# Filler matmuls on the tensor engine in the token-routing phase, written to spare columns of the logits bank

A Trainium2 kernel in raw Bass, reviewed for correctness before it was run.

## The reference

~~~python
import numpy as np
import jax
import jax.numpy as jnp
def _softmax(x, axis=-1):
    return jax.nn.softmax(x, axis=axis)
def _gelu(x):
    return jax.nn.gelu(x, approximate=True)
def _silu(x):
    return jax.nn.silu(x)
def _sigmoid(x):
    return jax.nn.sigmoid(x)
def _layernorm(x, axis=-1, eps=1e-05):
    m = jnp.mean(x, axis=axis, keepdims=True)
    v = jnp.var(x, axis=axis, keepdims=True)
    return (x - m) / jnp.sqrt(v + eps)
def _scatter_add(tgt, idx, src, axis=0):
    return tgt.at[idx].add(src)
def _segment_sum(src, seg, n):
    return jax.ops.segment_sum(src, seg, n)
kernel_name = 'mk_gnn_ffn_d1_gnn_r64_27c195'
def setup_inputs(seed: int=0):
    np.random.seed(seed)
    _w = jnp.asarray
    def _rec_inputs():
        import jax
        import jax.numpy as jnp
        _gk = jax.random.key(seed)
        x = -0.0003713 + 1 * jax.random.normal(jax.random.fold_in(_gk, 1), (50000, 256), jnp.float32)
        src = jax.random.randint(jax.random.fold_in(_gk, 2), (25000,), 0, 50000, jnp.int32)
        dst = jax.random.randint(jax.random.fold_in(_gk, 3), (25000,), 0, 50000, jnp.int32)
        _o = jnp.argsort(dst, stable=True)
        src = src[_o]
        dst = dst[_o]
        edge_weight = 0.00107675 + 0.999702 * jax.random.normal(jax.random.fold_in(_gk, 12), (25000,), jnp.float32)
        return (x, src, dst, edge_weight)
    x, src, dst, edge_weight = _rec_inputs()
    def _L0_gnn_setup():
        import jax, jax.numpy as jnp
        import numpy as np
        N = 50000
        NNZ = 12500
        D = 256
        key = jax.random.key(seed)
        k1, k2, k3, k4 = jax.random.split(key, 4)
        m = jax.random.normal(k1, (N, D), dtype=jnp.float32)
        row = jnp.sort(jax.random.randint(k2, (NNZ,), 0, N))
        col = jax.random.randint(k3, (NNZ,), 0, N)
        vals = jax.random.normal(k4, (NNZ,), dtype=jnp.float32)
        return {'m': m, 'row': row, 'col': col, 'vals': vals}
    _L0_gnn_all = _L0_gnn_setup()
    _L0_gnn_in = {k: v for k, v in _L0_gnn_all.items() if k in ()}
    del _L0_gnn_all
    def _L0_ffn_setup():
        import math
        import jax, jax.numpy as jnp
        import numpy as np
        CAPACITY_FACTOR = 1.25
        key = jax.random.key(seed)
        ks = jax.random.split(key, 5)
        B, L, D, F, E = (8, 128, 256, 1024, 8)
        h = jax.random.normal(ks[0], (B, L, D), dtype=jnp.float32)
        gate_w = jax.random.normal(ks[1], (D, E), dtype=jnp.float32) * 0.02
        gate_b = jnp.zeros((E,), dtype=jnp.float32)
        w1 = jax.random.normal(ks[2], (E, D, F), dtype=jnp.float32) * (1.0 / math.sqrt(D))
        b1 = jnp.zeros((E, F), dtype=jnp.float32)
        w2 = jax.random.normal(ks[3], (E, F, D), dtype=jnp.float32) * (1.0 / math.sqrt(F))
        b2 = jnp.zeros((E, D), dtype=jnp.float32)
        return {'h': h, 'gate_w': gate_w, 'gate_b': gate_b, 'w1': w1, 'b1': b1, 'w2': w2, 'b2': b2}
    _L0_ffn_all = _L0_ffn_setup()
    _L0_ffn_in = {k: v for k, v in _L0_ffn_all.items() if k in ('gate_w', 'gate_b', 'w1', 'b1', 'w2', 'b2')}
    del _L0_ffn_all
    return {'x': x, 'src': src, 'dst': dst, 'edge_weight': edge_weight, 'L0_ffn_gate_w': _L0_ffn_in['gate_w'], 'L0_ffn_gate_b': _L0_ffn_in['gate_b'], 'L0_ffn_w1': _L0_ffn_in['w1'], 'L0_ffn_b1': _L0_ffn_in['b1'], 'L0_ffn_w2': _L0_ffn_in['w2'], 'L0_ffn_b2': _L0_ffn_in['b2']}
def reference(x, src, dst, edge_weight, L0_ffn_gate_w, L0_ffn_gate_b, L0_ffn_w1, L0_ffn_b1, L0_ffn_w2, L0_ffn_b2):
    import jax
    import jax.numpy as jnp
    def _L0_gnn_ref(m, row, col, vals):
        import jax, jax.numpy as jnp
        import numpy as np
        N = 50000
        NNZ = 12500
        D = 256
        H = m.astype(jnp.float16)
        v = vals.astype(jnp.float16)
        msgs = H[col] * v[:, None]
        out = jax.ops.segment_sum(msgs, row, num_segments=N)
        return out.astype(m.dtype)
    def _L0_ffn_ref(h, gate_w, gate_b, w1, b1, w2, b2):
        import math
        import jax, jax.numpy as jnp
        import numpy as np
        CAPACITY_FACTOR = 1.25
        B, L, D = h.shape
        E = gate_w.shape[1]
        T = B * L
        C = max(1, math.ceil(CAPACITY_FACTOR * T / E))
        x = h.reshape(T, D)
        logits = x @ gate_w + gate_b
        probs = jax.nn.softmax(logits, axis=-1)
        idx = jnp.argmax(probs, axis=-1)
        prb = jnp.take_along_axis(probs, idx[:, None], axis=1)[:, 0]
        one_hot = jax.nn.one_hot(idx, E, dtype=jnp.float32)
        pos = (jnp.cumsum(one_hot, axis=0) * one_hot).sum(-1).astype(jnp.int32) - 1
        kept = pos < C
        pos_safe = jnp.where(kept, pos, C)
        buf = jnp.zeros((E, C, D), dtype=h.dtype).at[idx, pos_safe].set(x, mode='drop')
        hmid = jax.nn.relu(jnp.einsum('ecd,edf->ecf', buf, w1) + b1[:, None, :])
        ybuf = jnp.einsum('ecf,efd->ecd', hmid, w2) + b2[:, None, :]
        pos_g = jnp.minimum(pos, C - 1)
        y_tok = ybuf[idx, pos_g] * (prb * kept)[:, None]
        y = y_tok.reshape(B, L, D)
        y = jnp.nan_to_num(y, nan=0.0, posinf=10000.0, neginf=-10000.0)
        return y
    x = x + _L0_gnn_ref(_layernorm(x, axis=-1), src, dst, edge_weight)
    x = x + _L0_ffn_ref(_layernorm(x, axis=-1)[None], L0_ffn_gate_w, L0_ffn_gate_b, L0_ffn_w1, L0_ffn_b1, L0_ffn_w2, L0_ffn_b2)[0]
    return x
_drawn_inputs = setup_inputs
def setup_inputs(seed=0):
    import zlib
    import numpy as np
    out = dict(_drawn_inputs(seed))
    spreads = {'L0_ffn_gate_b': (0.0, 0.1), 'L0_ffn_b1': (0.0, 0.742), 'L0_ffn_b2': (0.0, 0.524)}
    factors = {}
    for name, (base, spread) in spreads.items():
        noise = np.random.default_rng([zlib.crc32(name.encode()), seed]).standard_normal(out[name].shape)
        drawn = base * np.exp(spread * noise) if base else spread * noise
        out[name] = jnp.asarray(drawn.astype(out[name].dtype))
    for name, factor in factors.items():
        out[name] = (out[name] * factor).astype(out[name].dtype)
    return out
~~~

## The kernel before

This version passed the check below.

Parts that the change does not touch are left out, as marked.

~~~python
import math
from contextlib import ExitStack
import concourse.bass as bass
from concourse import mybir
ALU = mybir.AluOpType
ACT = mybir.ActivationFunctionType
AX = mybir.AxisListType
F32 = mybir.dt.float32
F32R = mybir.dt.float32r
F16 = mybir.dt.float16
I32 = mybir.dt.int32
U8 = mybir.dt.uint8
P = 128
G = 8
STEP = G * P
EPS = 1e-5
CAPACITY_FACTOR = 1.25
FLAG = float(1 << 20)
MEAN, RSTD, TOKEN, LOGIT = 0, 1, 2, 3
RING = 8
AGGS = 4
class Count:
# ... lines 23 to 29 left out
HOLD = 12
INPUTS = 6
# ... lines 32 to 39 left out
def edge_and_constants(nc, ctx, t):
    x, src, dst, weight = t["x"], t["src"], t["dst"], t["weight"]
    agg = t["agg"]
    N, D = x.shape
    M = src.shape[0]
    S = -(-M // STEP)
    LAST = S - 1
    REPEATED = S * STEP - M
# ... lines 48 to 50 left out
    def sb(name, shape, dt):
        return ctx.enter_context(nc.sbuf_tensor(name, shape, dt))
    def sem(name):
        return ctx.enter_context(nc.semaphore(name))
# ... lines 55 to 76 left out
    target = sb("target", [P, HOLD, G], I32)
    ones, before, ident, eps = t["ones"], t["before"], t["ident"], t["eps"]
    ps_sum = ctx.enter_context(nc.psum_tensor("ps_sum", [P, G, D], F32))
    ps_cnt = ctx.enter_context(nc.psum_tensor("ps_cnt", [P, 512], F32))
# ... lines 81 to 99 left out
    BANKS = G * D // 512
    PER_BANK = G // BANKS
# ... lines 102 to 104 left out
    ZEROS = agg_v.shape[0]
    assert S // HOLD >= 2
    with nc.Block() as block:
        @block.sync
        def _(sp):
# ... lines 110 to 136 left out
            WF = raw.shape[1] // 2
# ... lines 138 to 143 left out
        def _(pool):
            pool.memset(before[:], 1.0).then_inc(pool_set, 1)
            pool.memset(ident[:], 0.0).then_inc(pool_set, 1)
            pool.iota(spare_i[:], [[P, G]], base=N, channel_multiplier=1).then_inc(pool_set, 1)
            pool.wait_ge(pool_set, 3)
            pool.affine_select(out=before[:], in_=before[:], compare_op=ALU.is_gt, fill=0.0, base=0,
                               pattern=[[1, P]], channel_multiplier=-1).then_inc(pool_set, 1)
            pool.affine_select(out=ident[:], in_=ident[:], compare_op=ALU.not_equal, fill=1.0, base=0,
                               pattern=[[-1, P]], channel_multiplier=1).then_inc(pool_set, 1)
            def gather(s, c):
# ... lines 154 to 179 left out
            HEAD = (INPUTS + 4) * G
            SPREAD = S * G - HEAD
# ... lines 182 to 220 left out
        def _(v):
            v.memset(zeros[:], 0.0).then_inc(set_up, 1)
            v.memset(eps[:], EPS).then_inc(set_up, 1)
            v.memset(ones[:], 1.0)
            v.wait_ge(pool_set, 5)
            v.tensor_copy(spare[:], spare_i[:]).then_inc(step, 1)
            v.wait_ge(step, 1)
            SET, PER = 1, 6
# ... lines 229 to 233 left out
            def body(i, r):
# ... lines 235 to 262 left out
                v.scalar_tensor_tensor(out=offset[:, h, :], in0=mv[:, h, :, 0], scalar=-1.0, in1=rstd[:, h, :],
                                       op0=ALU.mult, op1=ALU.mult).then_inc(scale_ready, 1)
                masks(h, q, range(G // 2 + 1, G)).then_inc(step, n.inc())
                v.wait_ge(step, n.now())
                for c in range(G):
                    last = v.tensor_tensor(earlier[:, h, c, :],
                                           same[:, h, c, :].rearrange("j (p a) -> j a p", a=G)[:, c, :],
                                           before[:], ALU.mult)
                last.then_inc(masks_ready, 1)
                v.wait_ge(norm_done, s + 1)
                for c in range(G):
                    last = v.tensor_scalar(msg[:, h, c, :], norm16[:, h, c, :], w32[:, h, c:c + 1], None, ALU.mult)
                last.then_inc(msg_ready, 1)
                v.wait_ge(counted, s + 1)
                v.scalar_tensor_tensor(out=shift[:], in0=ps_cnt[:, 0:G], scalar=0.5, in1=shift[:],
                                       op0=ALU.is_gt, op1=ALU.mult).then_inc(step, n.inc())
                v.wait_ge(step, n.now())
                if not (isinstance(i, int) and i == 0):
                    v.wait_ge(added[r], 16 * G * i)
                v.tensor_tensor(target[:, r, :], shift[:], srcf[:, h, :], ALU.add).then_inc(edge_done, 1)
                assert n.n == PER, n.n
            steps(v, S, HOLD, body)
        @block.tensor
        def _(pe):
            def body(i, r):
                s, h = HOLD * i + r, r % 2
                seen = lambda b, c: same[:, h, b, :].rearrange("j (p a) -> j a p", a=G)[:, c, :]
                pe.wait_ge(masks_ready, s + 1)
                if not (isinstance(i, int) and s == 0):
                    pe.wait_ge(edge_done, s)
                for c in range(G):
                    for b in range(c):
                        pe.matmul(ps_cnt[:, c:c + 1], seen(b, c), ones[:, 0:1], start=(b == 0), stop=False)
                    last = pe.matmul(ps_cnt[:, c:c + 1], earlier[:, h, c, :], ones[:, 0:1],
                                     start=(c == 0), stop=True)
                last.then_inc(counted, 1)
                pe.wait_ge(msg_ready, s + 1)
                for k in range(BANKS):
                    if not (isinstance(i, int) and s == 0):
                        pe.wait_ge(sums_out, BANKS * (s - 1) + k + 1)
                    for c in range(k * PER_BANK, (k + 1) * PER_BANK):
                        for b in range(G):
                            last = pe.matmul(ps_sum[:, c, :], seen(b, c), msg[:, h, b, :],
                                             start=(b == 0), stop=(b == G - 1))
                    last.then_inc(summed, 1)
            steps(pe, S, HOLD, body)
def route_tokens(nc, ctx, t):
    x, agg, slots, out = t["x"], t["agg"], t["slots"], t["out"]
    gate_w, gate_b = t["gate_w"], t["gate_b"]
    N, D = x.shape
    E = gate_w.shape[1]
    KD = D // P
    W = slots.shape[1]
    C, QUEUE, UNIT, UMAX = t["C"], t["QUEUE"], t["UNIT"], t["UMAX"]
    S = -(-N // STEP)
    LAST = S - 1
    REPEATED = S * STEP - N
    assert LAST % RING == 0 and RING % AGGS == 0 and S // RING >= 3
    def base_of(i, r):
        s = RING * i + r
        return N - STEP if (isinstance(i, int) and s == LAST) else i * (RING * STEP) + r * STEP
    def next_of(i, r):
        return (i, r + 1) if r + 1 < RING else (i + 1, 0)
    def before_of(i, r, back):
        return (i, r - back) if r >= back else (i - 1, r - back + RING)
    def sb(name, shape, dt):
        return ctx.enter_context(nc.sbuf_tensor(name, shape, dt))
    def sem(name):
        return ctx.enter_context(nc.semaphore(name))
    x1 = sb("x1", [P, RING, G, D], F32)
    at = sb("at", [P, AGGS, G, D], F16)
    rec = sb("rec", [P, RING, G, W], F32)
    h = sb("h", [P, 2, G, D], F32)
    hT = sb("hT", [P, G * KD, P], F32)
    gw = sb("gw", [P, KD, E], F32)
    b1, b1c, blank = t["b1"], t["b1c"], t["blank"]
    B1 = b1c.shape[1]
    BLANK = blank.shape[1] * P
    b1r = sb("b1r", [B1, P], F32)
    gb = sb("gb", [P, E], F32)
    ident16 = sb("ident16", [P, P], F16)
    stats = sb("t_stats", [P, G, 6], F32)
    std = sb("t_std", [P, 2, G], F32)
    shift = sb("t_shift", [P, 2, G], F32)
    token_i = sb("token_i", [P, G], I32)
    token = sb("token", [P, 2, G], F32)
    stride = sb("stride", [P, 1], F32)
    repeat = sb("repeat", [P, 1], F32)
    expert_i = sb("expert_i", [P, E], I32)
    expert = sb("expert", [P, E], F32)
    prefer = sb("prefer", [P, E], F32)
    fresh = sb("fresh", [P, G], F16)
    stale = sb("stale", [P, G], F32)
    upto = sb("upto", [P, P], F16)
    cand = sb("cand", [P, G, E], F32)
    top = sb("top", [P, G], F32)
    best = sb("best", [P, 2, G], F32)
    hot = sb("hot", [P, 2, G, E], F16)
    place = sb("place", [P, 2, G + 1, E], F32)
    own = sb("own", [P, G, E], F32)
    where = sb("where", [P, G], F32)
    full = sb("full", [P, G], F32)
    slot_i = sb("slot_i", [P, RING, G], I32)
    ones, before, ident, eps = t["ones"], t["before"], t["ident"], t["eps"]
    ps_A = ctx.enter_context(nc.psum_tensor("ps_A", [P, G, D], F32))
    ps_T = ctx.enter_context(nc.psum_tensor("ps_T", [P, 2, 4, P], F32))
    ps_L = ctx.enter_context(nc.psum_tensor("ps_L", [P, 512], F32))
    ps_R = ctx.enter_context(nc.psum_tensor("ps_R", [P, 512], F32))
    logits = ps_L[:, 0:G * E].rearrange("p (g e) -> p g e", g=G)
    ranks = ps_R[:, 0:(G + 1) * E].rearrange("p (g e) -> p g e", g=G + 1)
    bound_i = sb("bound_i", [1, E, UMAX], I32)
    filled = sb("filled", [1, E], F32)
    queued = sb("queued", [1, E], F32)
    over = sb("over", [1, E, UMAX], F32)
    beyond = sb("beyond", [1, E, UMAX], F32)
    count = sb("count", [1, E], F32)
    wholes = sb("wholes", [1, E], F32)
    halves = sb("halves", [1, E], F32)
    begin = sb("begin", [1, E + 1], F32)
    offset = sb("offset", [1, E], F32)
    half_at = sb("half_at", [1, E], F32)
    first_unit, first_row, first_blank = t["first_unit"], t["first_row"], t["first_blank"]
    half_unit, half_row = t["half_unit"], t["half_row"]
    consts = sem("t_consts")
    b1_turned = sem("b1_turned")
    b1_ready = sem("b1_ready")
    blank_set = sem("blank_set")
    counts_ready = sem("counts_ready")
    blanked = sem("blanked")
    split = sem("t_split")
    pool_set = sem("t_pool_set")
    vector_set = sem("t_vector_set")
    x_loaded = [sem(f"x_loaded{r}") for r in range(RING)]
    agg_loaded = [sem(f"agg_loaded{r}") for r in range(AGGS)]
    agg_up = sem("agg_up")
    x1_ready = sem("x1_ready")
    stats_ready = sem("t_stats_ready")
    std_ready = sem("t_std_ready")
    norm_ready = sem("norm_ready")
    token_next = sem("token_next")
    h_ready = sem("h_ready")
    turned = sem("turned")
    hT_ready = sem("hT_ready")
    gated = sem("gated")
    hot_ready = sem("hot_ready")
    ranked = sem("ranked")
    slot_ready = sem("slot_ready")
    out_written = [sem(f"out_written{r}") for r in range(RING)]
    sent = [sem(f"sent{r}") for r in range(RING)]
    step = sem("t_step")
    scaled = sem("t_scaled")
    chosen = sem("t_chosen")
    placed = sem("t_placed")
    BANKS = G * KD * P // 512
    PER_BANK = G * KD // BANKS
    LEAD = 3
    with nc.Block() as block:
        @block.sync
        def _(sp):
            def load(i, r):
                s = RING * i + r
                b = base_of(i, r)
                if not (isinstance(i, int) and s < AGGS):
                    sp.wait_ge(agg_up, s + 1 - AGGS)
                    sp.nop(nofuse=True)
                sp.dma_start(at[:, r % AGGS], agg[bass.ds(b, STEP), :].rearrange("(p g) d -> p g d", g=G))\
                    .then_inc(agg_loaded[r % AGGS], 16)
                if not (isinstance(i, int) and i == 0):
                    sp.wait_ge(out_written[r], 16 * i)
                    sp.nop(nofuse=True)
                    sp.wait_ge(h_ready, BANKS * (s + 1 - RING))
                    sp.nop(nofuse=True)
                sp.dma_start(x1[:, r], x[bass.ds(b, STEP), :].rearrange("(p g) d -> p g d", g=G))\
                    .then_inc(x_loaded[r], 16)
            def store(i, r):
                sp.wait_ge(x1_ready, RING * i + r + 1)
                sp.nop(nofuse=True)
                sp.dma_start(out[bass.ds(base_of(i, r), STEP), :].rearrange("(p g) d -> p g d", g=G), x1[:, r])\
                    .then_inc(out_written[r], 16)
            def body(i, r):
                if not (isinstance(i, int) and RING * i + r < LEAD):
                    store(*before_of(i, r, LEAD))
                load(i, r)
                if isinstance(i, int) and RING * i + r == 0:
                    sp.dma_start(gw[:], gate_w.rearrange("(k p) e -> p k e", p=P)).then_inc(consts, 16)
                    sp.dma_start(gb[:], gate_b.partition_broadcast(P)).then_inc(consts, 16)
                    sp.dma_start(b1r[:], b1.rearrange("e (k p) -> (e k) p", p=P)).then_inc(consts, 16)
            steps(sp, S, RING, body)
            n = S // RING
            for back in range(LEAD - 1, 0, -1):
                store(*before_of(n, 0, back))
            sp.wait_ge(out_written[RING - 1], 16 * n)
            store(n, 0)
            for r in range(RING):
                sp.wait_ge(out_written[r], 16 * (n + (r == 0)))
            sp.wait_ge(counts_ready, 1)
            sp.wait_ge(blank_set, 2)
            for e in range(E):
                row = sp.value_load(first_blank[0:1, e:e + 1], min_val=0, max_val=E * QUEUE - BLANK)
                sp.dma_start(slots[bass.ds(row, BLANK), :].rearrange("(p s) w -> p s w", p=P), blank[:])\
                    .then_inc(blanked, 16)
            sp.wait_ge(blanked, 16 * E)
        @block.gpsimd
        def _(pool):
            pool.iota(token_i[:], [[1, G]], base=0, channel_multiplier=G).then_inc(pool_set, 1)
            pool.iota(expert_i[:], [[1, E]], base=0, channel_multiplier=0).then_inc(pool_set, 1)
            pool.iota(bound_i[:], [[0, E], [UNIT, UMAX]], base=0, channel_multiplier=0).then_inc(pool_set, 1)
            pool.memset(fresh[:], 1.0).then_inc(pool_set, 1)
            pool.memset(upto[:], 1.0).then_inc(pool_set, 1)
            pool.wait_ge(pool_set, 5)
            pool.affine_select(out=fresh[:], in_=fresh[:], compare_op=ALU.is_ge, fill=0.0, base=-REPEATED,
                               pattern=[[1, G]], channel_multiplier=G).then_inc(pool_set, 1)
            pool.affine_select(out=upto[:], in_=upto[:], compare_op=ALU.is_ge, fill=0.0, base=0,
                               pattern=[[1, P]], channel_multiplier=-1).then_inc(pool_set, 1)
            raw, whi, wlo = t["raw"], t["whi"], t["wlo"]
            PIECE = 512
            parts = [slice(c, c + PIECE) for c in range(0, raw.shape[1], PIECE)]
            for part in parts:
                last = pool.tensor_copy(whi[:, 0, part], raw[:, part])
            last.then_inc(split, 1)
            pool.wait_ge(split, 1)
            for part in parts:
                last = pool.tensor_tensor(wlo[:, 0, part], raw[:, part], whi[:, 0, part].bitcast(F32), ALU.subtract)
            last.then_inc(split, 1)
            def body(i, r):
                s = RING * i + r
                pool.wait_ge(slot_ready, s + 1)
                pool.wait_ge(token_next, s + 1)
                pool.nop(nofuse=True)
                for g in range(G):
                    pool.indirect_dma_start(
                        out=slots[:, :], out_offset=bass.IndirectOffsetOnAxis(ap=slot_i[:, r, g:g + 1], axis=0),
                        in_=rec[:, r, g, :], in_offset=None, bounds_check=E * QUEUE - 1, oob_is_err=False,
                    ).then_inc(sent[r], 16)
            steps(pool, S, RING, body)
            for r in range(RING):
                pool.wait_ge(sent[r], 16 * G * (S // RING + (r < S % RING)))
        @block.scalar
        def _(act):
            act.wait_ge(vector_set, 1)
            def deviation(i, r):
                s = RING * i + r
                act.wait_ge(stats_ready, s + 1)
                act.activation(std[:, r % 2, :], rec[:, r, :, RSTD], ACT.Sqrt, bias=eps[:, 0:1])\
                    .then_inc(std_ready, 1)
            def number(i, r):
                s = RING * i + r
                q = r % 2
                last_step = isinstance(i, int) and s == LAST
                if not (isinstance(i, int) and i == 0):
                    act.wait_ge(sent[r], 16 * G * i)
                if not (isinstance(i, int) and s == 0):
                    act.wait_ge(token_next, s)
                act.activation(rec[:, r, :, TOKEN].bitcast(I32), token[:, q, :], ACT.Identity,
                               bias=repeat[:, 0:1] if last_step else 0.0)
                act.activation(token[:, 1 - q, :], token[:, q, :], ACT.Identity, bias=stride[:, 0:1])\
                    .then_inc(token_next, 1)
            def body(i, r):
                s = RING * i + r
                q = r % 2
                number(i, r)
                act.wait_ge(norm_ready, s + 1)
                if not (isinstance(i, int) and s < 2):
                    act.wait_ge(turned, BANKS * (s - 1))
                act.nop(nofuse=True)
                def normalise(k):
                    for g in range(k * G // BANKS, (k + 1) * G // BANKS):
                        last = act.activation(h[:, q, g, :], x1[:, r, g, :], ACT.Identity,
                                              bias=shift[:, q, g:g + 1], scale=rec[:, r, g, RSTD:RSTD + 1])
                    last.then_inc(h_ready, 1)
                def copy(k):
                    if k == 0 and not (isinstance(i, int) and s < 1):
                        act.wait_ge(gated, s)
                    act.wait_ge(turned, BANKS * s + k + 1)
                    part = slice(k * PER_BANK, (k + 1) * PER_BANK)
                    act.activation(hT[:, part, :], ps_T[:, k % 2], ACT.Copy).then_inc(hT_ready, 1)
                normalise(0)
                normalise(1)
                if not (isinstance(i, int) and s == LAST):
                    deviation(*next_of(i, r))
                copy(0)
                normalise(2)
                copy(1)
                normalise(3)
                copy(2)
                copy(3)
            deviation(0, 0)
            steps(act, S, RING, body)
        @block.tensor
        def _(pe):
            def aggregate(i, r):
                s = RING * i + r
                pe.wait_ge(agg_loaded[r % AGGS], 16 * ((RING // AGGS) * i + r // AGGS + 1))
                if not (isinstance(i, int) and s == 0):
                    pe.wait_ge(x1_ready, s)
                for g in range(G):
                    last = pe.matmul(ps_A[:, g, :], ident16[:], at[:, r % AGGS, g, :], start=True, stop=True)
                last.then_inc(agg_up, 1)
            def rank(i, r):
                s = RING * i + r
                q = r % 2
                pe.wait_ge(hot_ready, s + 1)
                if not (isinstance(i, int) and s < 1):
                    pe.wait_ge(slot_ready, s)
                for g in range(G):
                    pe.matmul(ranks[:, 0:g + 1, :], before[:],
                              hot[:, q, g, :].unsqueeze(1).broadcast_to([P, g + 1, E]),
                              start=(g == 0), stop=False, skip_group_check=True)
                for g in range(G - 1):
                    pe.matmul(ranks[:, g + 1:G, :], upto[:],
                              hot[:, q, g, :].unsqueeze(1).broadcast_to([P, G - 1 - g, E]),
                              start=False, stop=False, skip_group_check=True)
                for g in range(G):
                    last = pe.matmul(ranks[:, G, :], ones[:], hot[:, q, g, :],
                                     start=False, stop=(g == G - 1), skip_group_check=True)
                last.then_inc(ranked, 1)
            def gate(i, r, k):
                s = RING * i + r
                q = r % 2
                pe.wait_ge(hT_ready, BANKS * s + k + 1)
                if k == 0:
                    if not (isinstance(i, int) and s < 1):
                        pe.wait_ge(hot_ready, s)
                    pe.matmul(logits, ident[:], gb[:].unsqueeze(1).broadcast_to([P, G, E]),
                              start=True, stop=False, skip_group_check=True)
                for g in range(k * G // BANKS, (k + 1) * G // BANKS):
                    for kd in range(KD):
                        last = pe.matmul(logits[:, g, :], hT[:, g * KD + kd, :], gw[:, kd, :],
                                         start=False, stop=(kd == KD - 1), skip_group_check=True)
                if k == BANKS - 1:
                    last.then_inc(gated, 1)
            def turn(i, r, k):
                s = RING * i + r
                q = r % 2
                pe.wait_ge(h_ready, BANKS * s + k + 1)
                if not (isinstance(i, int) and s < 1 and k < 2):
                    pe.wait_ge(hT_ready, BANKS * s + k - 1)
                for n in range(PER_BANK):
                    g, kd = divmod(k * PER_BANK + n, KD)
                    last = pe.transpose(ps_T[:, k % 2, n, :], h[:, q, g, kd * P:(kd + 1) * P], ident[:])
                last.then_inc(turned, 1)
            def body(i, r):
                s = RING * i + r
                turn(i, r, 0)
                turn(i, r, 1)
                if isinstance(i, int) and s == 0:
                    aggregate(0, 2)
                else:
                    rank(*before_of(i, r, 1))
                gate(i, r, 0)
                turn(i, r, 2)
                gate(i, r, 1)
                turn(i, r, 3)
                gate(i, r, 2)
                if not (isinstance(i, int) and s > LAST - 3):
                    aggregate(*((i, r + 3) if r + 3 < RING else (i + 1, r + 3 - RING)))
                gate(i, r, 3)
            pe.wait_ge(vector_set, 1)
            aggregate(0, 0)
            pe.wait_ge(consts, 48)
            pe.transpose(ps_L[:, 0:B1], b1r[:], ident[0:B1, 0:B1]).then_inc(b1_turned, 1)
            aggregate(0, 1)
            pe.wait_ge(b1_ready, 1)
            n = S // RING
            for r in range(RING):
                body(0, r)
            with pe.Fori(1, n - 1) as i:
                for r in range(RING):
                    body(i, r)
            for r in range(RING):
                body(n - 1, r)
            body(n, 0)
            rank(n, 0)
        @block.vector
        def _(v):
            v.tensor_copy(ident16[:], ident[:])
            v.memset(stride[:], float(STEP))
            v.memset(repeat[:], -float(REPEATED))
            v.memset(place[:, 1, G, :], 0.0)
            v.wait_ge(pool_set, 7)
            v.tensor_scalar(stale[:], fresh[:], -FLAG, FLAG, ALU.mult, ALU.add)
            v.tensor_copy(expert[:], expert_i[:]).then_inc(step, 1)
            v.wait_ge(step, 1)
            v.tensor_scalar(prefer[:], expert[:], -1.0, float(E), ALU.mult, ALU.add).then_inc(step, 1)
            v.wait_ge(step, 2)
            v.tensor_copy(token[:, 0, :], token_i[:]).then_inc(vector_set, 1)
            v.memset(blank[:], 0.0).then_inc(blank_set, 1)
            v.wait_ge(blank_set, 1)
            v.memset(blank[:, :, TOKEN:TOKEN + 1].bitcast(I32), 1 << 20).then_inc(blank_set, 1)
            SET = 2
            def add(i, r):
                s = RING * i + r
                v.wait_ge(agg_up, s + 1)
                v.wait_ge(x_loaded[r], 16 * (i + 1))
                v.tensor_tensor(x1[:, r], ps_A[:], x1[:, r], ALU.add).then_inc(x1_ready, 1)
            def statistics(i, r):
                s = RING * i + r
                v.wait_ge(x1_ready, s + 1)
                for g in range(G):
                    last = v.bn_stats(stats[:, g, :], x1[:, r, g, :])
                last.then_inc(step, 1)
                if not (isinstance(i, int) and i == 0):
                    v.wait_ge(sent[r], 16 * G * i)
                v.wait_ge(step, s + (1 + SET))
                v.nop(nofuse=True)
                for g in range(G):
                    last = v.bn_aggr(rec[:, r, g, MEAN:RSTD + 1], stats[:, g, :])
                last.then_inc(stats_ready, 1)
            def scales(i, r):
                s = RING * i + r
                q = r % 2
                v.wait_ge(std_ready, s + 1)
                v.reciprocal(rec[:, r, :, RSTD], std[:, q, :]).then_inc(scaled, 1)
                v.wait_ge(scaled, s + 1)
                if not (isinstance(i, int) and s < 2):
                    v.wait_ge(h_ready, BANKS * (s - 1))
                v.scalar_tensor_tensor(out=shift[:, q, :], in0=rec[:, r, :, MEAN], scalar=-1.0,
                                       in1=rec[:, r, :, RSTD], op0=ALU.mult, op1=ALU.mult).then_inc(norm_ready, 1)
            def choice(i, r):
                s = RING * i + r
                q = r % 2
                n = Count(s * 4)
                last_step = isinstance(i, int) and s == LAST
                v.wait_ge(gated, s + 1)
                v.tensor_reduce(top[:], logits, AX.X, ALU.max).then_inc(chosen, n.inc())
                v.wait_ge(chosen, n.now())
                less = rec[:, r, :, LOGIT:LOGIT + E]
                v.tensor_tensor(less, logits, top[:].unsqueeze(2).broadcast_to([P, G, E]), ALU.subtract)\
                    .then_inc(chosen, n.inc())
                v.wait_ge(chosen, n.now())
                v.scalar_tensor_tensor(out=cand[:], in0=less, scalar=0.0,
                                       in1=prefer[:].unsqueeze(1).broadcast_to([P, G, E]),
                                       op0=ALU.is_equal, op1=ALU.mult).then_inc(chosen, n.inc())
                v.wait_ge(chosen, n.now())
                v.tensor_reduce(best[:, q, :], cand[:], AX.X, ALU.max).then_inc(chosen, n.inc())
                v.wait_ge(chosen, n.now())
                assert n.n == 4
                first = own[:] if last_step else hot[:, q]
                pick = v.tensor_tensor(first, cand[:], best[:, q, :].unsqueeze(2).broadcast_to([P, G, E]), ALU.is_equal)
                if last_step:
                    pick.then_inc(chosen, 1)
                    v.wait_ge(chosen, n.now() + 1)
                    pick = v.tensor_tensor(hot[:, q], own[:], fresh[:].unsqueeze(2).broadcast_to([P, G, E]), ALU.mult)
                pick.then_inc(hot_ready, 1)
            def slot(i, r):
                s = RING * i + r
                q = r % 2
                n = Count(s * 4)
                last_step = isinstance(i, int) and s == LAST
                v.wait_ge(ranked, s + 1)
                v.wait_ge(hot_ready, s + 1)
                v.tensor_tensor(place[:, q], ranks,
                                place[:, 1 - q, G, :].unsqueeze(1).broadcast_to([P, G + 1, E]),
                                ALU.add).then_inc(placed, n.inc())
                v.wait_ge(placed, n.now())
                v.tensor_tensor(own[:], place[:, q, 0:G, :], hot[:, q], ALU.mult).then_inc(placed, n.inc())
                v.wait_ge(placed, n.now())
                v.tensor_reduce(where[:], own[:], AX.X, ALU.add).then_inc(placed, n.inc())
                v.wait_ge(placed, n.now())
                v.tensor_scalar(full[:], where[:], float(C), FLAG, ALU.is_ge, ALU.mult)
                v.scalar_tensor_tensor(out=where[:], in0=best[:, q, :], scalar=-float(QUEUE), in1=where[:],
                                       op0=ALU.mult, op1=ALU.add).then_inc(placed, n.inc())
                v.wait_ge(placed, n.now())
                assert n.n == 4
# ... lines 727 to 747 left out
            v.wait_ge(b1_turned, 1)
            v.tensor_copy(b1c[:], ps_L[:, 0:B1]).then_inc(b1_ready, 1)
            scales(0, 0)
            add(0, 1)
# ... lines 752 to 767 left out
            v.scalar_tensor_tensor(out=filled[:], in0=expert[0:1, :], scalar=float(QUEUE), in1=queued[:],
                                   op0=ALU.mult, op1=ALU.add)
            v.tensor_tensor(over[:], queued[:].unsqueeze(2).broadcast_to([1, E, UMAX]), bound_i[:], ALU.is_gt)\
                .then_inc(step, n.inc())
            v.wait_ge(step, n.now())
            v.tensor_reduce(count[:], over[:], AX.X, ALU.add).then_inc(step, n.inc())
            v.tensor_scalar(queued[:], queued[:], -float(UNIT // 2), None, ALU.add).then_inc(step, n.inc())
            v.wait_ge(step, n.now())
            v.tensor_tensor(beyond[:], queued[:].unsqueeze(2).broadcast_to([1, E, UMAX]), bound_i[:], ALU.is_gt)\
                .then_inc(step, n.inc())
            v.tensor_scalar(wholes[:], count[:], -1.0, 1.0, ALU.add, ALU.max).then_inc(step, n.inc())
# ... lines 779 to 806 left out
def run_experts(nc, ctx, t):
# ... lines 808 to 811 left out
    E, D, F = w1.shape
    N = out.shape[0]
    W = slots.shape[1]
    QUEUE, UNIT, UMAX = t["QUEUE"], t["UNIT"], t["UMAX"]
    KD, KF = D // P, F // P
    SUB = UNIT // P
    WF = KD * F
    assert KF * D == WF and E >= 6 and E % 2 == 0
    HUGE = 1e4
    LEAD, KEEP = 3, 4
    def sb(name, shape, dt):
        return ctx.enter_context(nc.sbuf_tensor(name, shape, dt))
    def sem(name):
        return ctx.enter_context(nc.semaphore(name))
# ... lines 826 to 850 left out
    ps_T = ctx.enter_context(nc.psum_tensor("u_T", [P, KD, UNIT], F32))
    ps_H = ctx.enter_context(nc.psum_tensor("u_H", [P, 2, UNIT], F32))
    ps_Y = ctx.enter_context(nc.psum_tensor("u_Y", [P, SUB, 512], F32))
# ... lines 854 to 879 left out
    SEED = dict(y_clear=1, kept=1, prob_ready=1, hid_ready=KF, y_read=1, y_ready=KEEP,
# ... lines 881 to 900 left out
    with nc.Block() as block:
# ... lines 902 to 929 left out
        def _(pool):
# ... lines 931 to 935 left out
            PIECE = 512
# ... lines 937 to 952 left out
            def gather(u):
# ... lines 954 to 957 left out
                for s in range(SUB):
                    pool.indirect_dma_start(
                        out=x1[:, s, :], out_offset=None, in_=out[:, :],
                        in_offset=bass.IndirectOffsetOnAxis(ap=rec[:, s, TOKEN:TOKEN + 1].bitcast(I32), axis=0),
                        bounds_check=N - 1, oob_is_err=False,
                    ).then_inc(gathered, 16)
            for first in range(LEAD):
                gather(first)
            load_weights(1)
            def expert(e, buf, begin, end):
# ... lines 968 to 973 left out
                def unit(u, subs):
# ... lines 975 to 977 left out
                    for s in range(subs):
                        pool.indirect_dma_start(
                            out=out[:, :], out_offset=bass.IndirectOffsetOnAxis(ap=token[:, s:s + 1], axis=0),
                            in_=yo[:, s, :], in_offset=None, bounds_check=N - 1, oob_is_err=False,
                        ).then_inc(y_sent, 16 * SUB // subs)
                    pool.wait_ge(y_sent, 16 * SUB * (u + 1))
# ... lines 984 to 1029 left out
        def _(v):
# ... lines 1031 to 1033 left out
            PER = 6
# ... lines 1035 to 1139 left out
def build_program(nc, x, src, dst, edge_weight, gate_w, gate_b, w1, b1, w2, b2, out):
    N, D = x.shape
    E = gate_w.shape[1]
    C = max(1, math.ceil(CAPACITY_FACTOR * N / E))
    UNIT = 4 * P
    UMAX = -(-C // UNIT)
    QUEUE = (UMAX + 1) * UNIT
    W = LOGIT + E
    AGG = -(-(N + STEP) // (16 * P)) * (16 * P)
    t = dict(x=x, src=src, dst=dst, weight=edge_weight, gate_w=gate_w, gate_b=gate_b, w1=w1, b1=b1,
             w2=w2, b2=b2, out=out, C=C, QUEUE=QUEUE, UNIT=UNIT, UMAX=UMAX)
    t["agg"] = nc.dram_tensor("agg", (AGG, D), F16, kind="Internal").ap()
    t["slots"] = nc.dram_tensor("slots", (E * QUEUE, W), F32, kind="Internal").ap()
    with ExitStack() as outer:
        t["ident"] = outer.enter_context(nc.sbuf_tensor("ident", [P, P], F32))
        t["before"] = outer.enter_context(nc.sbuf_tensor("before", [P, P], F16))
        t["ones"] = outer.enter_context(nc.sbuf_tensor("ones", [P, P], F16))
        t["eps"] = outer.enter_context(nc.sbuf_tensor("eps", [P, 1], F32))
        for name, n in (("first_unit", E + 1), ("first_row", E), ("first_blank", E),
                        ("half_unit", E), ("half_row", E)):
            t[name] = outer.enter_context(nc.sbuf_tensor(name, [1, n], I32))
        WF = w1.shape[1] * w1.shape[2] // P
        t["raw"] = outer.enter_context(nc.sbuf_tensor("raw", [P, 2 * WF], F32))
        t["blank"] = outer.enter_context(nc.sbuf_tensor("blank", [P, (UNIT + UNIT // 2) // P, W], F32))
        t["b1c"] = outer.enter_context(nc.sbuf_tensor("b1c", [P, w1.shape[0] * w1.shape[2] // P], F32))
        with ExitStack() as ctx:
            edge_and_constants(nc, ctx, t)
        t["whi"] = outer.enter_context(nc.sbuf_tensor("whi", [P, 2, 2 * WF], F32R))
        t["wlo"] = outer.enter_context(nc.sbuf_tensor("wlo", [P, 2, 2 * WF], F32R))
# ... lines 1169 to 1171 left out
_INS = ["x", "src", "dst", "edge_weight", "L0_ffn_gate_w", "L0_ffn_gate_b", "L0_ffn_w1", "L0_ffn_b1",
        "L0_ffn_w2", "L0_ffn_b2"]
def kernel(**inputs):
# ... lines 1175 to 1177 left out
    from concourse.bass_utils import run_bass_kernel_spmd as _run
    nc = _bacc.Bacc("TRN2", target_bir_lowering=False, num_devices=1)
    arrays, args = {}, []
    for name in _INS:
        a = _np.ascontiguousarray(inputs[name])
        arrays[f"in_{name}"] = a
        args.append(nc.dram_tensor(f"in_{name}", a.shape, _mybir.dt.from_np(a.dtype), kind="ExternalInput").ap())
    out = nc.dram_tensor("out_x", inputs["x"].shape, _mybir.dt.float32, kind="ExternalOutput").ap()
# ... lines 1186 to 1189 left out
~~~

## The change

The routing phase leaves the tensor engine with idle gaps while it waits for normalised tiles and transposed copies, and idle gaps let its clock fall back to half rate. The change issues two short bursts of four dependency-free matmuls per step, one after the ranking matmuls and one before the third gate piece. They multiply the constant tiles `ones` and `before` and write columns 128 to 511 of `ps_L`, which nothing reads. They add no waits and no semaphore increments, so the protocol between the engines stays as it was.

~~~diff
--- before.py
+++ after.py
@@ -369,8 +369,10 @@
     ps_L = ctx.enter_context(nc.psum_tensor("ps_L", [P, 512], F32))
     ps_R = ctx.enter_context(nc.psum_tensor("ps_R", [P, 512], F32))
     logits = ps_L[:, 0:G * E].rearrange("p (g e) -> p g e", g=G)
     ranks = ps_R[:, 0:(G + 1) * E].rearrange("p (g e) -> p g e", g=G + 1)
+    unread = ps_L[:, P:4 * P].rearrange("p (n c) -> p n c", n=3)
+    FILL = 4
     bound_i = sb("bound_i", [1, E, UMAX], I32)
     filled = sb("filled", [1, E], F32)
     queued = sb("queued", [1, E], F32)
     over = sb("over", [1, E, UMAX], F32)
@@ -590,8 +592,12 @@
                         last = pe.matmul(logits[:, g, :], hT[:, g * KD + kd, :], gw[:, kd, :],
                                          start=False, stop=(kd == KD - 1), skip_group_check=True)
                 if k == BANKS - 1:
                     last.then_inc(gated, 1)
+            def fill():
+                for _ in range(FILL):
+                    pe.matmul(unread, ones[:], before[:].unsqueeze(1).broadcast_to([P, 3, P]),
+                              start=False, stop=True, skip_group_check=True)
             def turn(i, r, k):
                 s = RING * i + r
                 q = r % 2
                 pe.wait_ge(h_ready, BANKS * s + k + 1)
@@ -608,12 +614,15 @@
                 if isinstance(i, int) and s == 0:
                     aggregate(0, 2)
                 else:
                     rank(*before_of(i, r, 1))
+                    fill()
                 gate(i, r, 0)
                 turn(i, r, 2)
                 gate(i, r, 1)
                 turn(i, r, 3)
+                if not (isinstance(i, int) and s == 0):
+                    fill()
                 gate(i, r, 2)
                 if not (isinstance(i, int) and s > LAST - 3):
                     aggregate(*((i, r + 3) if r + 3 < RING else (i + 1, r + 3 - RING)))
                 gate(i, r, 3)
~~~

## The check

The check is the build for the chip, then a run in the instruction-level simulator with its race detector on. The run must end, and the outputs must be finite and agree with the reference within bounds. The ways it can end:

A. it passes
B. a data race: two accesses to the same memory (SBUF, PSUM or DRAM) that nothing orders, a PSUM bank conflict among them
C. a semaphore race: a wait that different increments can meet, or an increment or clear that is not ordered with a wait and can change what the wait sees
D. deadlock or hang: instructions wait on each other for ever, whether the build finds the cycle, the simulator stops, or the run times out
E. NaN or inf turns up in an output or on the way
F. wrong values: finite, but they differ from the reference by more than the check allows
G. a read of memory that was never written or still holds another tile's data, or an access out of bounds
H. the build refuses the kernel: no space, an operand or instruction that the hardware rules do not allow, or a check of the builder such as low-precision accumulation
I. the chip stops the program with an error

## The review, before the run

**PSUM bank shared with the vector engine (greatest risk).** `unread` lies in the same 2 KiB bank as `logits`: `ps_L` is `[P, 512]` F32, logits take columns 0 to 63, and the filler takes 128 to 511. Disjoint columns do not help, because the Trainium skill's PSUM page says two engines on one bank and quadrant collide whatever the columns. So every vector access to `ps_L` must be ordered against both bursts.

- The vector engine reads `logits` in `choice(s)` in two instructions, the `tensor_reduce` into `top` and the subtract into `less`. Each increments `chosen`, which the vector engine waits on before it goes on, so both are complete before `pick.then_inc(hot_ready, 1)`.
- The first burst in body s follows `rank(*before_of(i, r, 1))`. That call waits `pe.wait_ge(hot_ready, s + 1)` with its own s equal to body s minus 1, so `hot_ready >= s`. All reads by `choice(s-1)` are then finished. This is the same value `gate(i, r, 0)` waits for before it writes the bank.
- `choice(s)` starts only after `v.wait_ge(gated, s + 1)`. The increment sits on the last matmul of `gate(i, r, 3)`, after both bursts in PE order, and PE matmuls complete in order.
- The second burst falls between `turn(i, r, 3)` and `gate(i, r, 2)`. In that window the vector engine may be in `slot(s-1)`, which reads `ps_R`, and the scalar engine reads `ps_T`. Neither is this bank.
- `v.tensor_copy(b1c[:], ps_L[:, 0:B1])` is closed by `pe.wait_ge(b1_ready, 1)` before the first body.

**Written bits.** The second burst runs inside the open logits accumulation. A `start=True` there would clear the bits of the whole bank, and gates 2 and 3 would overwrite the bias and lose it. The filler uses `start=False`, so it clears nothing and sets bits only on columns 128 to 511. `stop=True` has no effect on the bits; each gate group already stops mid-bank and later groups still accumulate.

**Never-written columns.** The first burst to run is in step 1, since step 0 skips both. Columns 128 to 511 of this bank hold NaN then: the edge phase needs only five banks, and the b1 transpose wrote 64 columns. `gate(0, 0, 0)` opened with `start=True` on `logits`, which clears the bits over the entire bank. The first filler matmul therefore overwrites and the next three add. `rank` already depends on this rule: its `g = 1` matmul writes a column that its `g = 0` start did not cover. This is the place that deserves the least trust. It needs the simulator to keep the cleared bits of untouched columns after the gate's `stop=True`, which is how the bits are documented.

**Magnitudes.** A column of `ones.T @ before` sums to at most 127. Between two gate starts at most eight matmuls accumulate, so values stay near 1016. They are finite and unread.

**Shapes and dtypes.** `ones` and `before` are both F16 `[P, P]`, so K = 128 and M = 128. The moving operand is `[P, 3, P]` with a zero-step middle dimension, the form `rank` uses for `hot`. N = 384 is under 512. The output `[P, 3, P]` stays in one bank and is F32.

**Operands in SBUF.** `ones` and `before` are written in the earlier block and only read here; `rank` already reads both.

**Semaphores and loops.** The filler has no wait and no increment, so all counts hold. S = 49, n = 6; inside `Fori` the index is not an int, so both guards admit the filler. `body(n, 0)` runs both bursts, then `rank(n, 0)` ends the PE program. Later PE work in these banks belongs to a later block.

**Builder checks.** `skip_group_check=True` is set on the filler and on every gate matmul. PSUM use stays at 4 + 2 + 1 + 1 = 8 banks.

**Numerics.** No column of `logits` or `ranks` changes, so the expert choice and slots are the same.

Chances: A 93%, B 2%, C 0.5%, D 0.5%, E 1.5%, F 1%, G 0.5%, H 0.5%, I 0.5%.

Forecast: A.

## The result

The version passed the check. It also gave the right result on a Trainium2 chip.

## An earlier try

An earlier version of this change failed with a data race:

~~~text
PsumBankConflict: PSUM bank conflict (core 0): DVE READ(ps_R) and the earlier PE WRITE(ps_R) both use PSUM bank 7, partitions 0-31, and nothing orders them: the earlier instruction is PE instruction #2601 and engine DVE is only synchronized with PE instructions through #2597. Two engines may not access one 2048-byte PSUM bank within the same 32-partition quadrant at the same time, reads included and whether or not their bytes overlap (here partitions 0-127 on PE and 0-127 on DVE): the bank is one single-ported RAM per partition and the hardware does not arbitrate. On trn2 the NEFF runs to completion and NRT reports TRAINIUM_NC_ERROR_TYPE_PSUM_COLLISION (NRT_EXEC_COMPLETED_WITH_ERR, code 1004), a colliding read can return corrupted data and a colliding Activation or DVE write is mostly dropped; measured for every pairing of a PE write, an Activation read or write and a DVE read or write in one block, clean across quadrants and across banks. Order the two with a semaphore wait, or put them on different banks. (neuron-cc's scheduler fences such pairs, in a pass concourse does not run; Tile serializes the accesses to each PSUM bank.)
[cut]
~~~

From that version to this one:

~~~diff
--- before.py
+++ after.py
@@ -364,19 +364,19 @@
     full = sb("full", [P, G], F32)
     slot_i = sb("slot_i", [P, RING, G], I32)
     ones, before, ident, eps = t["ones"], t["before"], t["ident"], t["eps"]
     ps_A = ctx.enter_context(nc.psum_tensor("ps_A", [P, G, D], F32))
     ps_T = ctx.enter_context(nc.psum_tensor("ps_T", [P, 2, 4, P], F32))
     ps_L = ctx.enter_context(nc.psum_tensor("ps_L", [P, 512], F32))
     ps_R = ctx.enter_context(nc.psum_tensor("ps_R", [P, 512], F32))
     logits = ps_L[:, 0:G * E].rearrange("p (g e) -> p g e", g=G)
     ranks = ps_R[:, 0:(G + 1) * E].rearrange("p (g e) -> p g e", g=G + 1)
-    unread = ps_R[:, P:4 * P].rearrange("p (n c) -> p n c", n=3)
+    unread = ps_L[:, P:4 * P].rearrange("p (n c) -> p n c", n=3)
     FILL = 4
     bound_i = sb("bound_i", [1, E, UMAX], I32)
     filled = sb("filled", [1, E], F32)
     queued = sb("queued", [1, E], F32)
     over = sb("over", [1, E, UMAX], F32)
     beyond = sb("beyond", [1, E, UMAX], F32)
     count = sb("count", [1, E], F32)
     wholes = sb("wholes", [1, E], F32)
     halves = sb("halves", [1, E], F32)
~~~

## Which parts matter

Each of these was run through the same check:

- the change without its part at lines 612 to 612 (from `gate(i, r, 0)`) of the kernel before: passed the check

## Why

The evidence that decides is the earlier try. It differs from this version in one line: `unread` was a slice of `ps_R` and is now a slice of `ps_L`. Neither burst changed its place.

**Why `ps_R` raced.** `rank` ends with `last.then_inc(ranked, 1)`, and the first burst follows it in PE order. In `slot`, the vector engine passes `v.wait_ge(ranked, s + 1)` and reads `ranks`, and by then PE may be writing the filler. No wait stands between the two. The message fits this: DVE is synchronized with PE through #2597, and the named write is #2601, four instructions later, as `FILL = 4` gives. Columns 128 to 511 against columns 0 to 71 did not help, because the conflict is per bank and quadrant. The Trainium skill's PSUM page gives the same rule.

**Why the first burst is safe in `ps_L`.** The release of that bank to the vector engine is `gated`, and its return to PE is `hot_ready`. In body s the call `rank(*before_of(i, r, 1))` runs with step s-1, so its `pe.wait_ge(hot_ready, s + 1)` asks for the value s. The count reaches s with the final `pick` of `choice(s-1)`. Before `pick`, the vector engine has waited on `chosen` for both reads of `logits`. The burst comes after that wait.

**Why the second burst is safe.** It stands after `gate(i, r, 0)`, which waits for the same `hot_ready` value, and before `gate(i, r, 3)`, whose last matmul carries `last.then_inc(gated, 1)`. `choice(s)` cannot read the bank before that increment, and PE matmuls complete in order. The run without the first burst passed, so the second burst needs nothing from the first. No run of the first burst alone is shown.

**Why the logits stay right.** The second burst lies inside an open accumulation. With `start=False` it clears no written bits, so `gate(i, r, 2)` and `gate(i, r, 3)` still add to the bias that `gate(i, r, 0)` put down. Its columns are disjoint from columns 0 to 63, so it adds nothing to the logits.

**Small variations, of which the first two would break it (not run).**
- A fill after `gate(i, r, 3)` would follow the `gated` increment and race `choice(s)`, the earlier try's fault moved to the other bank.
- `start=True` on the second burst would clear the whole bank's bits. Groups 4 to 7 would then overwrite their bias and give wrong values.
- The same flag on the first burst would be harmless to the logits, since `gate(i, r, 0)` opens with `start=True` afterwards.

**What is not settled.** By the rule of the bits, the filler's first write in step 1 overwrites unwritten columns. The outputs do not prove it, since nothing shown reads those columns. No run shows whether the bursts keep the clock up or save time.

## On a chip

The version gave the right result on a Trainium2 chip, so the values came out right there in that run; a right result alone does not prove the order. A simulator pass alone leaves open whether the bursts close the idle gaps that lower the tensor engine's clock; the Trainium skill's TensorE page describes that clock gate, and no timing is shown.

## The review in hindsight

The forecast of A was right. The deciding step treated `ps_L` as one bank whatever the columns and then asked, for each burst, which side owned it: `hot_ready >= s` before the first burst, and the `gated` increment after both. The earlier try failed on exactly that question in `ps_R`, where the burst came after the `ranked` increment.

The written-bits step was also sound: it saw that `start=False` matters in the second burst, inside the open accumulation.

One ranking is open to doubt. The review gave its least trust to the never-written columns. The runs show that the choice of bank was a place where this change could fail. The review did put that bank first in its order of risk.

## What to carry to other kernels

When matmuls with no reader are added, choose their PSUM bank by who owns it at that point in the engine's order, not by free columns alone. Place them after the wait that takes the bank back and before the increment that hands it over; four matmuls after the hand-over increment were enough for a bank conflict. If the bank holds an open accumulation, keep the start flag off, since by the PSUM rules a start clears the written bits of the whole bank on the quadrants it touches.
